# First raw-Bass version of an AdaLN block: windowed attention and routed MoE, pipelined over eight batches with hand-placed semaphores

A Trainium2 kernel in raw Bass, reviewed for correctness before it was run.

## The reference

~~~python
import numpy as np
import jax
import jax.numpy as jnp
def _softmax(x, axis=-1):
    return jax.nn.softmax(x, axis=axis)
def _gelu(x):
    return jax.nn.gelu(x, approximate=True)
def _silu(x):
    return jax.nn.silu(x)
def _sigmoid(x):
    return jax.nn.sigmoid(x)
def _layernorm(x, axis=-1, eps=1e-05):
    m = jnp.mean(x, axis=axis, keepdims=True)
    v = jnp.var(x, axis=axis, keepdims=True)
    return (x - m) / jnp.sqrt(v + eps)
def _scatter_add(tgt, idx, src, axis=0):
    return tgt.at[idx].add(src)
def _segment_sum(src, seg, n):
    return jax.ops.segment_sum(src, seg, n)
kernel_name = 'mk_adaln_d1_jaxref_r8_1dbc68'
def setup_inputs(seed: int=0):
    np.random.seed(seed)
    _w = jnp.asarray
    def _L0_attn_setup():
        import jax, jax.numpy as jnp
        import numpy as np
        D_MODEL = 128
        NUM_HEADS = 16
        HEAD_DIM = D_MODEL // NUM_HEADS
        WINDOW_SIZE = 64
        SCALE = float(np.sqrt(HEAD_DIM))
        key = jax.random.key(seed)
        k1, k2, k3 = jax.random.split(key, 3)
        B, S = (4, 256)
        x = jax.random.normal(k1, (B, S, D_MODEL), dtype=jnp.float32)
        W_qkv = jax.random.normal(k2, (3 * D_MODEL, D_MODEL), dtype=jnp.float32) * (1.0 / np.sqrt(D_MODEL))
        W_o = jax.random.normal(k3, (D_MODEL, D_MODEL), dtype=jnp.float32) * (1.0 / np.sqrt(D_MODEL))
        return {'x': x, 'W_qkv': W_qkv, 'W_o': W_o}
    _L0_attn_in = _L0_attn_setup()
    def _L0_ffn_setup():
        import jax, jax.numpy as jnp
        import numpy as np
        H = 128
        I = 64
        E = 8
        TOPK = 2
        NGROUP = 4
        TOPKG = 2
        SCALE = 1.0
        B, S = (4, 128)
        def _gate(xf, gate_weight, bias):
            T = xf.shape[0]
            logits = xf @ gate_weight.T
            scores = jax.nn.sigmoid(logits)
            scores_for_choice = scores + bias[None, :]
            gsz = E // NGROUP
            grp = scores_for_choice.reshape(T, NGROUP, gsz)
            group_scores = jax.lax.top_k(grp, 2)[0].sum(-1)
            _, group_idx = jax.lax.top_k(group_scores, TOPKG)
            rows = jnp.arange(T)[:, None]
            group_mask = jnp.zeros((T, NGROUP), xf.dtype).at[rows, group_idx].set(1.0)
            score_mask = jnp.broadcast_to(group_mask[:, :, None], (T, NGROUP, gsz)).reshape(T, E)
            tmp_scores = jnp.where(score_mask > 0, scores_for_choice, 0.0)
            _, topk_idx = jax.lax.top_k(tmp_scores, TOPK)
            topk_weight = jnp.take_along_axis(scores, topk_idx, axis=1)
            if TOPK > 1:
                topk_weight = topk_weight / (topk_weight.sum(-1, keepdims=True) + 1e-20)
            topk_weight = topk_weight * SCALE
            return (topk_idx, topk_weight)
        key = jax.random.key(seed)
        k0, k1, k2, k3, k4 = jax.random.split(key, 5)
        return {'hidden_states': jax.random.normal(k0, (B, S, H), jnp.float32), 'gate_weight': jax.random.normal(k1, (E, H), jnp.float32) * (1.0 / np.sqrt(H)), 'e_score_correction_bias': jnp.zeros((E,), jnp.float32), 'gate_proj': jax.random.normal(k2, (E, I, H), jnp.float32) * 0.02, 'up_proj': jax.random.normal(k3, (E, I, H), jnp.float32) * 0.02, 'down_proj': jax.random.normal(k4, (E, H, I), jnp.float32) * 0.02}
    _L0_ffn_in = _L0_ffn_setup()
    _L0_c = _w((lambda *s: np.random.randn(*s).astype(np.float32) * 0.05)(8, 128))
    _L0_wmod = _w((lambda *s: np.random.randn(*s).astype(np.float32) * 0.05)(128, 6 * 128) * 128 ** (-0.5))
    _d = {'L0_attn_x': _L0_attn_in['x'], 'L0_attn_W_qkv': _L0_attn_in['W_qkv'], 'L0_attn_W_o': _L0_attn_in['W_o'], 'L0_ffn_gate_weight': _L0_ffn_in['gate_weight'], 'L0_ffn_e_score_correction_bias': _L0_ffn_in['e_score_correction_bias'], 'L0_ffn_gate_proj': _L0_ffn_in['gate_proj'], 'L0_ffn_up_proj': _L0_ffn_in['up_proj'], 'L0_ffn_down_proj': _L0_ffn_in['down_proj'], 'L0_c': _L0_c, 'L0_wmod': _L0_wmod}
    _x0 = _d['L0_attn_x']
    _d['L0_attn_x'] = jax.random.normal(jax.random.fold_in(jax.random.key(seed), 1), (8, 256, 128), dtype=_x0.dtype)
    del _x0
    return _d
def reference(L0_attn_x, L0_attn_W_qkv, L0_attn_W_o, L0_ffn_gate_weight, L0_ffn_e_score_correction_bias, L0_ffn_gate_proj, L0_ffn_up_proj, L0_ffn_down_proj, L0_c, L0_wmod):
    def _L0_attn_ref(x, W_qkv, W_o):
        import jax, jax.numpy as jnp
        import numpy as np
        D_MODEL = 128
        NUM_HEADS = 16
        HEAD_DIM = D_MODEL // NUM_HEADS
        WINDOW_SIZE = 64
        SCALE = float(np.sqrt(HEAD_DIM))
        B, S, _ = x.shape
        qkv = jnp.einsum('bsd,ed->bse', x, W_qkv)
        qkv = qkv.reshape(B, S, 3, NUM_HEADS, HEAD_DIM)
        qkv = jnp.transpose(qkv, (2, 0, 3, 1, 4))
        Q, K, V = (qkv[0], qkv[1], qkv[2])
        idx = jnp.arange(S)
        half = WINDOW_SIZE // 2
        mask = jnp.abs(idx[:, None] - idx[None, :]) <= half
        scores = jnp.einsum('bhqd,bhkd->bhqk', Q, K) / SCALE
        scores = jnp.where(mask[None, None], scores, -jnp.inf)
        attn = jax.nn.softmax(scores, axis=-1)
        out = jnp.einsum('bhqk,bhkd->bhqd', attn, V)
        out = jnp.transpose(out, (0, 2, 1, 3)).reshape(B, S, D_MODEL)
        return jnp.einsum('bsd,ed->bse', out, W_o)
    def _L0_ffn_ref(hidden_states, gate_weight, e_score_correction_bias, gate_proj, up_proj, down_proj):
        import jax, jax.numpy as jnp
        import numpy as np
        H = 128
        I = 64
        E = 8
        TOPK = 2
        NGROUP = 4
        TOPKG = 2
        SCALE = 1.0
        B, S = (4, 128)
        def _gate(xf, gate_weight, bias):
            T = xf.shape[0]
            logits = xf @ gate_weight.T
            scores = jax.nn.sigmoid(logits)
            scores_for_choice = scores + bias[None, :]
            gsz = E // NGROUP
            grp = scores_for_choice.reshape(T, NGROUP, gsz)
            group_scores = jax.lax.top_k(grp, 2)[0].sum(-1)
            _, group_idx = jax.lax.top_k(group_scores, TOPKG)
            rows = jnp.arange(T)[:, None]
            group_mask = jnp.zeros((T, NGROUP), xf.dtype).at[rows, group_idx].set(1.0)
            score_mask = jnp.broadcast_to(group_mask[:, :, None], (T, NGROUP, gsz)).reshape(T, E)
            tmp_scores = jnp.where(score_mask > 0, scores_for_choice, 0.0)
            _, topk_idx = jax.lax.top_k(tmp_scores, TOPK)
            topk_weight = jnp.take_along_axis(scores, topk_idx, axis=1)
            if TOPK > 1:
                topk_weight = topk_weight / (topk_weight.sum(-1, keepdims=True) + 1e-20)
            topk_weight = topk_weight * SCALE
            return (topk_idx, topk_weight)
        Bv, Sv, Hv = hidden_states.shape
        xf = hidden_states.reshape(-1, Hv).astype(jnp.float32)
        topk_idx, topk_weight = _gate(xf, gate_weight.astype(jnp.float32), e_score_correction_bias.astype(jnp.float32))
        y = jnp.zeros_like(xf)
        for e in range(E):
            combine_w = jnp.where(topk_idx == e, topk_weight, 0.0).sum(-1)
            g = xf @ gate_proj[e].T
            u = xf @ up_proj[e].T
            o = jax.nn.silu(g) * u @ down_proj[e].T
            y = y + combine_w[:, None] * o
        return y.reshape(Bv, Sv, Hv)
    x = L0_attn_x
    mod = (_silu(L0_c) @ L0_wmod).reshape(L0_c.shape[0], 6, 1, -1)
    sa, ca, ga, sb, cb, gb = (mod[:, 0], mod[:, 1], mod[:, 2], mod[:, 3], mod[:, 4], mod[:, 5])
    ga = (2 * (ga >= 0) - 1) * jnp.maximum(jnp.abs(ga), 0.25)
    gb = (2 * (gb >= 0) - 1) * jnp.maximum(jnp.abs(gb), 0.25)
    h = _layernorm(x, axis=-1) * (1 + ca) + sa
    x = x + ga * _L0_attn_ref(h, L0_attn_W_qkv, L0_attn_W_o)
    h = _layernorm(x, axis=-1) * (1 + cb) + sb
    x = x + gb * _L0_ffn_ref(h, L0_ffn_gate_weight, L0_ffn_e_score_correction_bias, L0_ffn_gate_proj, L0_ffn_up_proj, L0_ffn_down_proj)
    return x
_drawn_inputs = setup_inputs
def setup_inputs(seed=0):
    import zlib
    import numpy as np
    out = dict(_drawn_inputs(seed))
    spreads = {'L0_ffn_e_score_correction_bias': (0.0, 0.8)}
    factors = {'L0_ffn_gate_weight': 8.0,
     'L0_ffn_gate_proj': 8.0,
     'L0_ffn_up_proj': 8.0,
     'L0_ffn_down_proj': 8.0}
    for name, (base, spread) in spreads.items():
        noise = np.random.default_rng([zlib.crc32(name.encode()), seed]).standard_normal(out[name].shape)
        drawn = base * np.exp(spread * noise) if base else spread * noise
        out[name] = jnp.asarray(drawn.astype(out[name].dtype))
    for name, factor in factors.items():
        out[name] = (out[name] * factor).astype(out[name].dtype)
    return out
~~~

## The kernel

A first version; none has passed the check yet.

The kernel computes the whole AdaLN layer, with modulation, layernorm, 16-head windowed attention, grouped top-2 routing and eight experts, on five hand-synchronised engines. Each step overlaps attention of batch i with the FFN of batch i-1 and the projections of batch i+1. Scores use PSUM banks 0-3 in two halves and PV sums use banks 4-5, while banks 6 and 7 serve every other product of a step in turn. Softmax maxima come from a transposed reduce, and a matmul against block ones subtracts them inside PSUM.

~~~python
from contextlib import ExitStack
import numpy as np
import concourse.bass as bass
from concourse import mybir
ALU = mybir.AluOpType
ACT = mybir.ActivationFunctionType
AX = mybir.AxisListType
F32 = mybir.dt.float32
F32R = mybir.dt.float32r
BF16 = mybir.dt.bfloat16
B, S, D = 8, 256, 128
H, DH = 16, 8
HALF = 32
KB = 32
NKB = S // KB
WIN = KB + 2 * HALF
G = D // KB
NHG = H // G
BANKKB = 4
SC = BANKKB * WIN
VW = G * DH + G
E, I = 8, 64
NT = S // 128
EI = E * I
NC_ = EI // 128
NG, GSZ = 4, 2
TOPK = TOPKG = 2
EPS = 1e-5
GATE_MIN = 0.25
MASKED = -1e30
BANK = 512
ROUTE = 4 + 4 + 1 + 4 + 4
MODS = 6
SA, CA, GA, SB, CB, GB = range(MODS)
C_ID = 0
C_MASK = C_ID + 128
C_NI = C_MASK + 2 * KB
C_ONES = C_NI + KB
C_BD = C_ONES + 128
C_DEN = C_BD + G * DH
C_LG = C_DEN + G
C_LE = C_LG + NG * NG
C_END = C_LE + E * E
USE_LOOP = False
def constants():
    c = np.zeros((128, C_END), np.float32)
    p = np.arange(128)
    g, r = p // KB, p % KB
    c[:, C_ID:C_ID + 128] = np.eye(128)
    q = np.arange(KB)
    c[:, C_MASK:C_MASK + KB] = np.where(r[:, None] <= q[None], 0.0, MASKED)
    c[:, C_MASK + KB:C_MASK + 2 * KB] = np.where(q[None] <= r[:, None], 0.0, MASKED)
    c[:, C_NI:C_NI + KB] = np.where(r[:, None] == q[None], -1.0, 0.0)
    c[:, C_ONES:C_ONES + 128] = g[:, None] == g[None]
    c[:, C_BD:C_BD + G * DH] = g[:, None] == (np.arange(G * DH) // DH)[None]
    c[:, C_DEN:C_DEN + G] = g[:, None] == np.arange(G)[None]
    c[:, C_LG:C_LG + NG * NG] = (np.arange(NG)[None] < np.arange(NG)[:, None]).reshape(1, -1)
    c[:, C_LE:C_LE + E * E] = (np.arange(E)[None] < np.arange(E)[:, None]).reshape(1, -1)
    return c
def view(ap, dims):
    return bass.AP(ap.tensor, ap.offset, [list(ap.ap[0])] + [list(d) for d in dims])
def program(nc, x, wq, wk, wv, wo, gate_w, bias, w_gate, w_up, w_down, c_t, wmod, consts, out,
            use_loop=USE_LOOP):
    with ExitStack() as ctx:
        def sb(name, shape, dt=F32):
            return ctx.enter_context(nc.sbuf_tensor(name, shape, dt))
        def sem(name):
            return ctx.enter_context(nc.semaphore(name))
        con = sb("con", [128, C_END])
        wq_sb, wk_sb, wv_sb, wo_sb = (sb(n, [128, D]) for n in ("wq_sb", "wk_sb", "wv_sb", "wo_sb"))
        gw_sb = sb("gw_sb", [128, E])
        bias_sb = sb("bias_sb", [128, NT, E])
        wg_sb, wu_sb = sb("wg_sb", [128, EI]), sb("wu_sb", [128, EI])
        wd_sb = sb("wd_sb", [128, NC_, D])
        ct_sb = sb("ct_sb", [128, B])
        wm_sb = sb("wm_sb", [128, MODS * D])
        ct_t, silu2_c, silu_c = (sb(n, [128, B]) for n in ("ct_t", "silu2_c", "silu_c"))
        mod = sb("mod", [128, MODS, B])
        gsign, gabs, gsize = (sb(n, [128, 2, B]) for n in ("gsign", "gabs", "gsize"))
        gates = sb("gates", [128, 2, B])
        gate_row = sb("gate_row", [128, B, 2, D])
        ident_bf = sb("ident_bf", [128, 128], BF16)
        mask_bf = sb("mask_bf", [128, 2, KB], BF16)
        quad_ones = sb("quad_ones", [128, 128], F32R)
        minus_half = sb("minus_half", [128, NT])
        x_sb = sb("x_sb", [128, NT, D])
        stats1, mv1 = sb("stats1", [128, NT, 6]), sb("mv1", [128, NT, 2])
        veps1, rstd1 = sb("veps1", [128, NT]), sb("rstd1", [128, NT])
        xn1 = sb("xn1", [128, NT, D])
        h_t = sb("h_t", [128, S])
        q_pad = sb("q_pad", [128, HALF + S + HALF])
        k_t = sb("k_t", [128, S])
        k_heads = sb("k_heads", [128, NHG, NKB, G, KB])
        h_rep = sb("h_rep", [128, NKB, G, KB])
        v_bd = sb("v_bd", [128, NKB, NHG, VW])
        blkmax = sb("blkmax", [128, 2, 3 * NKB + 2])
        row_max = sb("row_max", [128, NKB])
        shift = sb("shift", [128, 2, HALF + S + HALF], F32R)
        probs = sb("probs", [128, 2, 2 * SC])
        o_t = sb("o_t", [VW, 2, 2 * S])
        rden = sb("rden", [128, NT, H])
        o_n, on_t = sb("o_n", [128, NT, D]), sb("on_t", [128, S])
        wo_g = sb("wo_g", [128, D])
        x_res, x1 = sb("x_res", [128, NT, D]), sb("x1", [128, NT, D])
        stats2, mv2 = sb("stats2", [128, NT, 6]), sb("mv2", [128, NT, 2])
        veps2, rstd2 = sb("veps2", [128, NT]), sb("rstd2", [128, NT])
        xn2 = sb("xn2", [128, NT, D])
        h2_t = sb("h2_t", [128, S])
        ex = sb("ex", [128, NT, E])
        exp1, score, choice = (sb(n, [128, NT, E]) for n in ("exp1", "score", "choice"))
        gsum, grank = sb("gsum", [128, NT, NG]), sb("grank", [128, NT, NG])
        ggt, geq, gtie, gall = (sb(n, [128, NT, NG, NG]) for n in ("ggt", "geq", "gtie", "gall"))
        tmp, rank, wsel, cw = (sb(n, [128, NT, E]) for n in ("tmp", "rank", "wsel", "cw"))
        egt, eeq, etie, eall = (sb(n, [128, NT, E, E]) for n in ("egt", "eeq", "etie", "eall"))
        wsum, wsum2, rsum = (sb(n, [128, NT]) for n in ("wsum", "wsum2", "rsum"))
        tanh_g, gate_a = sb("tanh_g", [128, EI]), sb("gate_a", [128, EI])
        act, act_w = sb("act", [128, NT, EI]), sb("act_w", [128, NT, EI])
        act_t = sb("act_t", [128, NT, NC_, 128])
        y_g, out_sb = sb("y_g", [128, NT, D]), sb("out_sb", [128, NT, D])
        ps = ctx.enter_context(nc.psum_tensor("ps", [128, 8, BANK], F32))
        OB, W0, W1 = 4, 6, 7
        w_loaded, consts_loaded, mod_loaded = sem("w_loaded"), sem("consts_loaded"), sem("mod_loaded")
        zeroed, silu_step, mod_step, consts_made = sem("zeroed"), sem("silu_step"), sem("mod_step"), sem("consts_made")
        dens_made, rank_gt = sem("dens_made"), sem("rank_gt")
        tanh_c_ready, mod_ps, gate_ps, gate_row_ready = (
            sem("tanh_c_ready"), sem("mod_ps"), sem("gate_ps"), sem("gate_row_ready"))
        x_loaded, k_loaded, out_stored = sem("x_loaded"), sem("k_loaded"), sem("out_stored")
        xt_ps, qk_ps, v_ps = sem("xt_ps"), sem("qk_ps"), sem("v_ps")
        scores_ps, shifted_ps, pv_ps = sem("scores_ps"), sem("shifted_ps"), sem("pv_ps")
        ot_ps, ont_ps, wo_ps = sem("ot_ps"), sem("ont_ps"), sem("wo_ps")
        h2t_ps, logits_ps, up_ps, actt_ps, down_ps = (
            sem("h2t_ps"), sem("logits_ps"), sem("up_ps"), sem("actt_ps"), sem("down_ps"))
        ln1_stat, ln1_var, xn1_ready, v_ready = sem("ln1_stat"), sem("ln1_var"), sem("xn1_ready"), sem("v_ready")
        max_step, shift_ready = sem("max_step"), sem("shift_ready")
        rden_ready, on_ready, x1_ready, ln2_stat, ln2_var, xn2_ready = (
            sem("rden_ready"), sem("on_ready"), sem("x1_ready"), sem("ln2_stat"), sem("ln2_var"), sem("xn2_ready"))
        route_step, cw_ready, gate_a_ready, act_ready, yg_ready = (
            sem("route_step"), sem("cw_ready"), sem("gate_a_ready"), sem("act_ready"), sem("yg_ready"))
        h_ready, q_ready, k_ready, probs_ready, o_ready, ont_ready = (
            sem("h_ready"), sem("q_ready"), sem("k_ready"), sem("probs_ready"), sem("o_ready"), sem("ont_ready"))
        h2_ready, ex_ready, tanh_ready, actt_ready = (
            sem("h2_ready"), sem("ex_ready"), sem("tanh_ready"), sem("actt_ready"))
        eps1_step, rstd1_ready, eps2_step, rstd2_ready = (
            sem("eps1_step"), sem("rstd1_ready"), sem("eps2_step"), sem("rstd2_ready"))
        hrep_ready, xres_ready, wog_ready, actw_ready, out_ready = (
            sem("hrep_ready"), sem("xres_ready"), sem("wog_ready"), sem("actw_ready"), sem("out_ready"))
        def wait(eng, s, b, per, k):
            v = b * per + k
            if isinstance(v, int) and v <= 0:
                return
            eng.wait_ge(s, v)
        def steps(eng, step):
            step(0, True, True, False)
            if use_loop:
                with eng.Fori(1, B - 1) as i:
                    step(i, True, True, True)
            else:
                for i in range(1, B - 1):
                    step(i, True, True, True)
            step(B - 1, False, True, True)
            step(B, False, False, True)
        ident = con[:, C_ID:C_ID + 128]
        block = ctx.enter_context(nc.Block())
        @block.sync
        def _(sp):
            def load_x(b):
                return sp.dma_start(x_sb[:], x[bass.ds(b, 1)].rearrange("a (t p) d -> p (a t) d", p=128))\
                         .then_inc(x_loaded, 16)
            def spread_k(b):
                wait(sp, k_ready, b, 1, 1)
                wait(sp, scores_ps, b, NHG, 0)
                for h in range(H):
                    sp.dma_start(k_heads[DH * h:DH * h + DH, h // G, :, h % G, :],
                                 k_t[DH * h:DH * h + DH, :].rearrange("p (b k) -> p b k", b=NKB)).then_inc(k_loaded, 16)
            def step(i, pre, att, ffn):
                if pre:
                    wait(sp, xres_ready, i, 1, 1)
                    wait(sp, xn1_ready, i, NT, NT)
                    load_x(i + 1)
                    spread_k(i + 1)
                if ffn:
                    wait(sp, out_ready, i - 1, 1, 1)
                    sp.dma_start(out[bass.ds(i - 1, 1)].rearrange("a (t p) d -> p (a t) d", p=128),
                                 out_sb[:]).then_inc(out_stored, 16)
            load_x(0)
            for dst, src in ((con, consts),):
                sp.dma_start(dst[:], src).then_inc(consts_loaded, 16)
            for dst, src in ((wq_sb, wq), (wk_sb, wk), (wv_sb, wv), (wo_sb, wo), (gw_sb, gate_w),
                             (bias_sb, bias), (wg_sb, w_gate), (wu_sb, w_up), (wd_sb, w_down)):
                sp.dma_start(dst[:], src).then_inc(w_loaded, 16)
            sp.wait_ge(zeroed, 4)
            spread_k(0)
            steps(sp, step)
            sp.wait_ge(out_stored, 16 * B)
        @block.gpsimd
        def _(pool):
            def norm_scale(b, var, mv, veps, step_done, rs, used, ready):
                wait(pool, var, b, NT, NT)
                nc.gpsimd.tensor_scalar(veps[:], mv[:, :, 1], EPS, None, ALU.add).then_inc(step_done, 1)
                wait(pool, step_done, b, 1, 1)
                wait(pool, used, b, NT, 0)
                nc.gpsimd.tensor_tensor(rs[:], veps[:], minus_half[:], ALU.pow).then_inc(ready, 1)
            def repeat_h(b):
                wait(pool, h_ready, b, 1, 1)
                wait(pool, v_ps, b, 2, 0)
                nc.gpsimd.tensor_copy(h_rep[:], view(h_t[:, 0:1], [[KB, NKB], [0, G], [1, KB]]))\
                  .then_inc(hrep_ready, 1)
            def step(i, pre, att, ffn):
                if att:
                    wait(pool, x_loaded, i, 16, 16)
                    wait(pool, x1_ready, i, 1, 0)
                    nc.gpsimd.tensor_copy(x_res[:], x_sb[:]).then_inc(xres_ready, 1)
                    wait(pool, wo_ps, i, 1, 0)
                    nc.gpsimd.tensor_tensor(
                        wo_g[:], wo_sb[:], gate_row[:, bass.ds(i, 1), 0, :].rearrange("p a d -> p (a d)"),
                        ALU.mult).then_inc(wog_ready, 1)
                if ffn:
                    for t in range(NT):
                        wait(pool, cw_ready, i - 1, 1, 1)
                        wait(pool, act_ready, i - 1, NT, t + 1)
                        wait(pool, actt_ps, i - 1, NT, 0)
                        nc.gpsimd.tensor_tensor(
                            act_w[:, t, :].rearrange("p (e i) -> p e i", e=E),
                            act[:, t, :].rearrange("p (e i) -> p e i", e=E),
                            view(cw[:, t, :], [[1, E], [0, I]]), ALU.mult).then_inc(actw_ready, 1)
                if pre:
                    norm_scale(i + 1, ln1_var, mv1, veps1, eps1_step, rstd1, xn1_ready, rstd1_ready)
                    repeat_h(i + 1)
                if ffn:
                    wait(pool, yg_ready, i - 1, 1, 1)
                    wait(pool, out_stored, i - 1, 16, 0)
                    nc.gpsimd.tensor_tensor(out_sb[:], y_g[:], x1[:], ALU.add).then_inc(out_ready, 1)
                if att:
                    norm_scale(i, ln2_var, mv2, veps2, eps2_step, rstd2, xn2_ready, rstd2_ready)
            nc.gpsimd.memset(minus_half[:], -0.5).then_inc(zeroed, 1)
            nc.gpsimd.memset(k_heads[:], 0.0).then_inc(zeroed, 1)
            nc.gpsimd.memset(q_pad[:], 0.0).then_inc(zeroed, 1)
            nc.gpsimd.memset(v_bd[:], 0.0).then_inc(zeroed, 1)
            pool.wait_ge(zeroed, 4)
            norm_scale(0, ln1_var, mv1, veps1, eps1_step, rstd1, xn1_ready, rstd1_ready)
            repeat_h(0)
            pool.wait_ge(w_loaded, 9 * 16)
            pool.wait_ge(gate_row_ready, 2)
            steps(pool, step)
        @block.scalar
        def _(act_e):
            def project_inputs(b):
                wait(act_e, xt_ps, b, 1, 1)
                wait(act_e, hrep_ready, b, 1, 0)
                nc.scalar.activation(h_t[:], ps[:, W0, 0:S], ACT.Identity,
                                     scale=mod[:, CA, bass.ds(b, 1)],
                                     bias=mod[:, SA, bass.ds(b, 1)]).then_inc(h_ready, 1)
                wait(act_e, qk_ps, b, 1, 1)
                wait(act_e, k_loaded, b, 16 * H, 0)
                nc.scalar.activation(k_t[:], ps[:, W0, S:2 * S], ACT.Copy).then_inc(k_ready, 1)
                wait(act_e, scores_ps, b, NHG, 0)
                nc.scalar.activation(q_pad[:, HALF:HALF + S], ps[:, W0, 0:S], ACT.Copy).then_inc(q_ready, 1)
            def exponentials(i, hg):
                wait(act_e, shifted_ps, i, NHG, hg + 1)
                wait(act_e, pv_ps, i, NHG, hg - 1)
                half = hg % 2
                nc.scalar.activation(probs[:, half, :].rearrange("p (b c) -> p b c", b=2),
                                     ps[:, 2 * half:2 * half + 2, 0:SC], ACT.Exp,
                                     scale=float(DH) ** -0.5).then_inc(probs_ready, 1)
            def keep_o(i, pair):
                wait(act_e, pv_ps, i, NHG, 2 * pair + 2)
                wait(act_e, ot_ps, i, 1, 0)
                nc.scalar.activation(o_t[:, pair, :], ps[0:VW, OB + pair, :], ACT.Copy).then_inc(o_ready, 1)
            def tanh_gate(b, t):
                wait(act_e, up_ps, b, NT, t + 1)
                wait(act_e, gate_a_ready, b, NT, t)
                nc.scalar.activation(tanh_g[:], ps[:, W0, :], ACT.Tanh, scale=0.5).then_inc(tanh_ready, 1)
            def keep_act_t(b, t):
                wait(act_e, actt_ps, b, NT, t + 1)
                nc.scalar.activation(act_t[:, t].rearrange("p c n -> p (c n)"), ps[:, W0 + t, :],
                                     ACT.Copy).then_inc(actt_ready, 1)
            def step(i, pre, att, ffn):
                if ffn:
                    wait(act_e, h2t_ps, i - 1, 1, 1)
                    nc.scalar.activation(h2_t[:], ps[:, W0, 0:S], ACT.Identity,
                                         scale=mod[:, CB, bass.ds(i - 1, 1)],
                                         bias=mod[:, SB, bass.ds(i - 1, 1)]).then_inc(h2_ready, 1)
                    wait(act_e, logits_ps, i - 1, 1, 1)
                    wait(act_e, route_step, i - 1, ROUTE, 0)
                    nc.scalar.activation(ex[:].rearrange("p t e -> p (t e)"), ps[:, W1, 0:NT * E], ACT.Exp,
                                         scale=-1.0).then_inc(ex_ready, 1)
                if att:
                    exponentials(i, 0)
                if ffn:
                    tanh_gate(i - 1, 0)
                if att:
                    exponentials(i, 1)
                if ffn:
                    tanh_gate(i - 1, 1)
                if att:
                    exponentials(i, 2)
                    keep_o(i, 0)
                if ffn:
                    keep_act_t(i - 1, 0)
                if att:
                    exponentials(i, 3)
                if ffn:
                    keep_act_t(i - 1, 1)
                if pre:
                    project_inputs(i + 1)
                if att:
                    keep_o(i, 1)
                    wait(act_e, ont_ps, i, 1, 1)
                    nc.scalar.activation(on_t[:], ps[:, W1, 0:S], ACT.Copy).then_inc(ont_ready, 1)
            act_e.dma_start(ct_sb[:], c_t).then_inc(mod_loaded, 16)
            act_e.dma_start(wm_sb[:], wmod).then_inc(mod_loaded, 16)
            nc.scalar.preload_act_table(ACT.Exp)
            act_e.wait_ge(mod_loaded, 32)
            nc.scalar.activation(ct_t[:], ct_sb[:], ACT.Tanh, scale=0.5).then_inc(tanh_c_ready, 1)
            act_e.wait_ge(mod_step, 6)
            act_e.wait_ge(zeroed, 4)
            project_inputs(0)
            for half in range(2):
                act_e.wait_ge(gate_ps, 2)
                nc.scalar.activation(gate_row[:, 4 * half:4 * half + 4].rearrange("p b w d -> p (b w d)"),
                                     ps[:, 2 * half:2 * half + 2, :].rearrange("p b c -> p (b c)"),
                                     ACT.Copy).then_inc(gate_row_ready, 1)
            steps(act_e, step)
        @block.tensor
        def _(pe):
            def transpose_norm(b, xn, ready, done):
                wait(pe, ready, b, NT, NT)
                for t in range(NT):
                    last = nc.tensor.transpose(ps[:, W0, t * 128:(t + 1) * 128], xn[:, t, :], ident)
                last.then_inc(done, 1)
            def transpose_x(b):
                wait(pe, v_ready, b, 2, 0)
                wait(pe, actt_ready, b - 2, NT, 1)
                transpose_norm(b, xn1, xn1_ready, xt_ps)
            def project_qk(b):
                wait(pe, h_ready, b, 1, 1)
                nc.tensor.matmul(ps[:, W0, 0:S], wq_sb[:], h_t[:], start=True, stop=True)
                nc.tensor.matmul(ps[:, W0, S:2 * S], wk_sb[:], h_t[:], start=True, stop=True)\
                  .then_inc(qk_ps, 1)
            def project_v(b, half):
                if half == 0:
                    wait(pe, hrep_ready, b, 1, 1)
                    wait(pe, k_ready, b, 1, 1)
                    wait(pe, q_ready, b, 1, 1)
                else:
                    wait(pe, v_ready, b, 2, 1)
                for j in range(BANKKB):
                    kb = half * BANKKB + j
                    last = nc.tensor.matmul(ps[:, W0, j * D:(j + 1) * D],
                                            h_rep[:, kb].rearrange("p g k -> p (g k)"), wv_sb[:],
                                            start=True, stop=True)
                last.then_inc(v_ps, 1)
            def scores(i, hg):
                half = hg % 2
                if hg == 0:
                    wait(pe, k_loaded, i, 16 * H, 16 * H)
                    wait(pe, q_ready, i, 1, 1)
                wait(pe, probs_ready, i, NHG, hg - 1)
                for kb in range(NKB):
                    bank, j = 2 * half + kb // BANKKB, kb % BANKKB
                    nc.tensor.matmul(ps[:, bank, j * WIN:(j + 1) * WIN],
                                     k_heads[:, hg, kb].rearrange("p g k -> p (g k)"),
                                     q_pad[:, kb * KB:kb * KB + WIN],
                                     start=(j == 0), stop=False, skip_group_check=True)
                for bank in (2 * half, 2 * half + 1):
                    last = nc.tensor.matmul(
                        view(ps[:, bank, 0:1], [[WIN, BANKKB], [2 * KB, 2], [1, KB]]), ident_bf[:],
                        view(mask_bf[:, 0, 0:1], [[0, BANKKB], [KB, 2], [1, KB]]),
                        start=False, stop=False, skip_group_check=True)
                last.then_inc(scores_ps, 1)
            def subtract_max(i, hg):
                half = hg % 2
                wait(pe, shift_ready, i, NHG, hg + 1)
                for j in range(2):
                    last = nc.tensor.matmul(
                        ps[:, 2 * half + j, 0:SC], quad_ones[:],
                        view(shift[:, half, j * BANKKB * KB:j * BANKKB * KB + 1], [[KB, BANKKB], [1, WIN]]),
                        start=False, stop=True, skip_group_check=True)
                last.then_inc(shifted_ps, 1)
            def weigh_values(i, hg):
                half = hg % 2
                wait(pe, probs_ready, i, NHG, hg + 1)
                if hg == 0:
                    wait(pe, v_ready, i, 2, 2)
                if half == 0:
                    wait(pe, o_ready, i - 1, 2, hg // 2 + 1)
                for kb in range(NKB):
                    lo, hi = max(0, (kb - 1) * KB), min(S, (kb + 2) * KB)
                    at = kb * WIN + lo - (kb - 1) * KB
                    last = nc.tensor.matmul(ps[0:VW, OB + hg // 2, half * S + lo:half * S + hi],
                                            v_bd[:, kb, hg, :], probs[:, half, at:at + hi - lo],
                                            start=(half == 0 and kb == 0), stop=(kb == NKB - 1),
                                            skip_group_check=True)
                last.then_inc(pv_ps, 1)
            def logits(b):
                wait(pe, h2_ready, b, 1, 1)
                wait(pe, x1_ready, b, 1, 1)
                for t in range(NT):
                    last = nc.tensor.matmul(ps[:, W1, t * E:(t + 1) * E], h2_t[:, t * 128:(t + 1) * 128],
                                            gw_sb[:], start=True, stop=True)
                last.then_inc(logits_ps, 1)
            def up(b, t):
                if t == 0:
                    wait(pe, ex_ready, b, 1, 1)
                else:
                    wait(pe, act_ready, b, NT, t)
                h2 = h2_t[:, t * 128:(t + 1) * 128]
                nc.tensor.matmul(ps[:, W0, :], h2, wg_sb[:], start=True, stop=True)
                nc.tensor.matmul(ps[:, W1, :], h2, wu_sb[:], start=True, stop=True).then_inc(up_ps, 1)
            def transpose_act(b, t):
                wait(pe, actw_ready, b, NT, t + 1)
                wait(pe, act_ready, b, NT, NT)
                for c in range(NC_):
                    last = nc.tensor.transpose(ps[:, W0 + t, c * 128:(c + 1) * 128],
                                               act_w[:, t, c * 128:(c + 1) * 128], ident)
                last.then_inc(actt_ps, 1)
            def down(b):
                wait(pe, actt_ready, b, NT, NT)
                for t in range(NT):
                    for c in range(NC_):
                        last = nc.tensor.matmul(ps[:, W1, t * D:(t + 1) * D], act_t[:, t, c, :],
                                                wd_sb[:, c, :], start=(c == 0), stop=(c == NC_ - 1))
                last.then_inc(down_ps, 1)
            def transpose_o(i):
                wait(pe, o_ready, i, 2, 2)
                wait(pe, yg_ready, i - 1, 1, 1)
                for t in range(NT):
                    for hg in range(NHG):
                        at = (t * NHG + hg) * VW
                        q0 = (hg % 2) * S + t * 128
                        last = nc.tensor.transpose(ps[:, W1, at:at + VW], o_t[:, hg // 2, q0:q0 + 128],
                                                   con[0:VW, C_ID:C_ID + VW])
                last.then_inc(ot_ps, 1)
            def transpose_on(i):
                wait(pe, on_ready, i, NT, NT)
                for t in range(NT):
                    last = nc.tensor.transpose(ps[:, W1, t * 128:(t + 1) * 128], o_n[:, t, :], ident)
                last.then_inc(ont_ps, 1)
            def output_projection(i):
                wait(pe, ont_ready, i, 1, 1)
                wait(pe, wog_ready, i, 1, 1)
                for t in range(NT):
                    last = nc.tensor.matmul(ps[:, W1, t * D:(t + 1) * D], on_t[:, t * 128:(t + 1) * 128],
                                            wo_g[:], start=True, stop=True)
                last.then_inc(wo_ps, 1)
            def step(i, pre, att, ffn):
                if att:
                    scores(i, 0)
                if ffn:
                    if pre:
                        wait(pe, v_ready, i, 2, 2)
                    transpose_norm(i - 1, xn2, xn2_ready, h2t_ps)
                if att:
                    scores(i, 1)
                if ffn:
                    logits(i - 1)
                if att:
                    subtract_max(i, 0)
                if ffn:
                    up(i - 1, 0)
                if att:
                    weigh_values(i, 0)
                    scores(i, 2)
                    subtract_max(i, 1)
                if ffn:
                    up(i - 1, 1)
                if att:
                    weigh_values(i, 1)
                    scores(i, 3)
                    subtract_max(i, 2)
                if ffn:
                    transpose_act(i - 1, 0)
                if att:
                    weigh_values(i, 2)
                    subtract_max(i, 3)
                if ffn:
                    transpose_act(i - 1, 1)
                if pre:
                    transpose_x(i + 1)
                if att:
                    weigh_values(i, 3)
                if ffn:
                    down(i - 1)
                if pre:
                    project_qk(i + 1)
                if att:
                    transpose_o(i)
                if pre:
                    project_v(i + 1, 0)
                if att:
                    transpose_on(i)
                if pre:
                    project_v(i + 1, 1)
                if att:
                    output_projection(i)
            pe.wait_ge(silu_step, 2)
            pe.wait_ge(mod_loaded, 32)
            for j in range(MODS):
                last = nc.tensor.matmul(ps[:, W0, j * B:(j + 1) * B], wm_sb[:, j * D:(j + 1) * D], silu_c[:],
                                        start=True, stop=True)
            last.then_inc(mod_ps, 1)
            pe.wait_ge(mod_step, 1)
            pe.wait_ge(consts_loaded, 16)
            transpose_x(0)
            pe.wait_ge(w_loaded, 9 * 16)
            project_qk(0)
            pe.wait_ge(mod_step, 6)
            for b in range(B):
                for w in range(2):
                    n = 2 * b + w
                    last = nc.tensor.matmul(ps[:, n // 4, (n % 4) * D:(n % 4 + 1) * D],
                                            view(gates[:, w, b:b + 1], [[0, 128]]), ident,
                                            start=True, stop=True)
                    if n == 8 or n == 15:
                        last.then_inc(gate_ps, 1)
            project_v(0, 0)
            project_v(0, 1)
            pe.wait_ge(gate_row_ready, 2)
            pe.wait_ge(consts_made, 5)
            steps(pe, step)
        @block.vector
        def _(dve):
            def norm_stats(b, xs, stats, stat, mv, var):
                for t in range(NT):
                    nc.vector.bn_stats(stats[:, t, :], xs[:, t, :]).then_inc(stat, 1)
                wait(dve, stat, b, NT, NT)
                for t in range(NT):
                    nc.vector.bn_aggr(mv[:, t, :], stats[:, t, :]).then_inc(var, 1)
            def normalise(b, xs, mv, rs, rs_ready, xn, ready):
                wait(dve, rs_ready, b, 1, 1)
                for t in range(NT):
                    nc.vector.tensor_scalar(xn[:, t, :], xs[:, t, :], mv[:, t, 0:1], rs[:, t:t + 1],
                                            ALU.subtract, ALU.mult).then_inc(ready, 1)
            def norm1(b):
                wait(dve, x_loaded, b, 16, 16)
                norm_stats(b, x_sb, stats1, ln1_stat, mv1, ln1_var)
            def norm1_apply(b):
                wait(dve, xt_ps, b, 1, 0)
                normalise(b, x_sb, mv1, rstd1, rstd1_ready, xn1, xn1_ready)
            def keep_v(b, half):
                wait(dve, v_ps, b, 2, half + 1)
                wait(dve, pv_ps, b, NHG, 0)
                nc.vector.tensor_tensor(
                    view(v_bd[:, half * BANKKB, 0, 0:1], [[VW, BANKKB * NHG], [1, G * DH]]),
                    view(ps[:, W0, 0:1], [[G * DH, BANKKB * NHG], [1, G * DH]]),
                    view(con[:, C_BD:C_BD + 1], [[0, BANKKB * NHG], [1, G * DH]]), ALU.mult).then_inc(v_ready, 1)
            def find_max(i, hg):
                half = hg % 2
                wait(dve, scores_ps, i, NHG, hg + 1)
                nc.vector.tensor_reduce(
                    blkmax[:, half, 1:1 + 3 * NKB],
                    view(ps[:, 2 * half, 0:1], [[BANK, 2], [KB, 3 * BANKKB], [1, KB]]),
                    AX.X, ALU.max, apply_transpose=True).then_inc(max_step, 1)
                wait(dve, max_step, i, 2 * NHG, 2 * hg + 1)
                nc.vector.tensor_reduce(row_max[:], view(blkmax[:, half, 0:1], [[3, NKB], [2, 3]]),
                                        AX.X, ALU.max).then_inc(max_step, 1)
                wait(dve, max_step, i, 2 * NHG, 2 * hg + 2)
                wait(dve, shifted_ps, i, NHG, hg - 1)
                nc.vector.tensor_tensor(
                    shift[:, half, HALF:HALF + S].rearrange("p (b q) -> p b q", b=NKB),
                    view(row_max[:], [[1, NKB], [0, KB]]),
                    view(con[:, C_NI:C_NI + 1], [[0, NKB], [1, KB]]), ALU.mult).then_inc(shift_ready, 1)
            def route(b):
                wait(dve, ex_ready, b, 1, 1)
                wait(dve, actw_ready, b, NT, 0)
                n = [0]
                def then(ins):
                    n[0] += 1
                    ins.then_inc(route_step, 1)
                    wait(dve, route_step, b, ROUTE, n[0])
                def before(dst_gt, dst_eq, dst_tie, dst_all, dst_rank, v, count, tie):
                    mine = view(v[:], [[count, NT], [1, count], [0, count]])
                    other = view(v[:], [[count, NT], [0, count], [1, count]])
                    nc.vector.tensor_tensor(dst_gt[:], other, mine, ALU.is_gt).then_inc(rank_gt, 1)
                    then(nc.vector.tensor_tensor(dst_eq[:], other, mine, ALU.is_equal))
                    then(nc.vector.tensor_tensor(
                        dst_tie[:].rearrange("p t a b -> p t (a b)"), dst_eq[:].rearrange("p t a b -> p t (a b)"),
                        view(con[:, tie:tie + 1], [[0, NT], [1, count * count]]), ALU.mult))
                    dve.wait_ge(rank_gt, b * 2 + (1 if count == NG else 2))
                    then(nc.vector.tensor_tensor(dst_all[:], dst_gt[:], dst_tie[:], ALU.add))
                    then(nc.vector.tensor_reduce(dst_rank[:].rearrange("p t a -> p (t a)"),
                                                 dst_all[:].rearrange("p t a b -> p (t a) b"), AX.X, ALU.add))
                flat = "p t e -> p (t e)"
                then(nc.vector.tensor_scalar(exp1[:], ex[:], 1.0, None, ALU.add))
                then(nc.vector.reciprocal(score[:], exp1[:]))
                then(nc.vector.tensor_tensor(choice[:], score[:], bias_sb[:], ALU.add))
                then(nc.vector.tensor_tensor(gsum[:], choice[:, :, 0::2], choice[:, :, 1::2], ALU.add))
                before(ggt, geq, gtie, gall, grank, gsum, NG, C_LG)
                then(nc.vector.scalar_tensor_tensor(
                    out=tmp[:].rearrange("p t (g e) -> p (t g) e", e=GSZ),
                    in0=view(grank[:], [[1, NT * NG], [0, GSZ]]), scalar=TOPKG - 0.5,
                    in1=choice[:].rearrange("p t (g e) -> p (t g) e", e=GSZ), op0=ALU.is_lt, op1=ALU.mult))
                before(egt, eeq, etie, eall, rank, tmp, E, C_LE)
                then(nc.vector.scalar_tensor_tensor(
                    out=wsel[:].rearrange(flat), in0=rank[:].rearrange(flat), scalar=TOPK - 0.5,
                    in1=score[:].rearrange(flat), op0=ALU.is_lt, op1=ALU.mult))
                then(nc.vector.tensor_reduce(wsum[:], wsel[:], AX.X, ALU.add))
                then(nc.vector.tensor_scalar(wsum2[:], wsum[:], 1e-20, 2.0, ALU.add, ALU.mult))
                then(nc.vector.reciprocal(rsum[:], wsum2[:]))
                nc.vector.tensor_tensor(cw[:], wsel[:], view(rsum[:], [[1, NT], [0, E]]), ALU.mult)\
                  .then_inc(cw_ready, 1)
                assert n[0] == ROUTE
            def activate(b, t):
                wait(dve, tanh_ready, b, NT, t + 1)
                nc.vector.scalar_tensor_tensor(out=gate_a[:], in0=tanh_g[:], scalar=1.0, in1=ps[:, W0, :],
                                               op0=ALU.add, op1=ALU.mult).then_inc(gate_a_ready, 1)
                wait(dve, gate_a_ready, b, NT, t + 1)
                wait(dve, actw_ready, b, NT, 0)
                nc.vector.tensor_tensor(act[:, t, :], gate_a[:], ps[:, W1, :], ALU.mult).then_inc(act_ready, 1)
            def step(i, pre, att, ffn):
                if att:
                    find_max(i, 0)
                    find_max(i, 1)
                if ffn:
                    route(i - 1)
                    activate(i - 1, 0)
                if att:
                    find_max(i, 2)
                if ffn:
                    activate(i - 1, 1)
                if pre:
                    norm1(i + 1)
                if att:
                    find_max(i, 3)
                if pre:
                    norm1_apply(i + 1)
                if ffn:
                    wait(dve, down_ps, i - 1, 1, 1)
                    wait(dve, out_ready, i - 1, 1, 0)
                    nc.vector.tensor_tensor(
                        y_g[:], ps[:, W1, 0:NT * D].rearrange("p (t d) -> p t d", t=NT),
                        view(gate_row[:, bass.ds(i - 1, 1), 1, :], [[0, NT], [1, D]]), ALU.mult)\
                      .then_inc(yg_ready, 1)
                if att:
                    wait(dve, ot_ps, i, 1, 1)
                    nc.vector.reciprocal(
                        rden[:].rearrange("p t (a g) -> p (t a) g", g=G),
                        view(ps[:, W1, G * DH:G * DH + 1], [[VW, NT * NHG], [1, G]])).then_inc(rden_ready, 1)
                if pre:
                    keep_v(i + 1, 0)
                if att:
                    wait(dve, rden_ready, i, 1, 1)
                    for t in range(NT):
                        nc.vector.tensor_tensor(
                            o_n[:, t, :].rearrange("p (a g d) -> p a g d", a=NHG, g=G),
                            view(ps[:, W1, t * NHG * VW:t * NHG * VW + 1], [[VW, NHG], [DH, G], [1, DH]]),
                            view(rden[:, t, 0:1], [[G, NHG], [1, G], [0, DH]]), ALU.mult).then_inc(on_ready, 1)
                if pre:
                    keep_v(i + 1, 1)
                if att:
                    wait(dve, wo_ps, i, 1, 1)
                    wait(dve, xres_ready, i, 1, 1)
                    wait(dve, out_ready, i, 1, 0)
                    nc.vector.tensor_tensor(x1[:], ps[:, W1, 0:NT * D].rearrange("p (t d) -> p t d", t=NT),
                                            x_res[:], ALU.add).then_inc(x1_ready, 1)
                    wait(dve, x1_ready, i, 1, 1)
                    norm_stats(i, x1, stats2, ln2_stat, mv2, ln2_var)
                    wait(dve, h2t_ps, i, 1, 0)
                    normalise(i, x1, mv2, rstd2, rstd2_ready, xn2, xn2_ready)
            dve.memset(blkmax[:], -3e38).then_inc(consts_made, 1)
            dve.memset(shift[:].bitcast(F32), 0.0).then_inc(consts_made, 1)
            norm1(0)
            dve.wait_ge(tanh_c_ready, 1)
            nc.vector.scalar_tensor_tensor(out=silu2_c[:], in0=ct_t[:], scalar=1.0, in1=ct_sb[:],
                                           op0=ALU.add, op1=ALU.mult).then_inc(silu_step, 1)
            dve.wait_ge(silu_step, 1)
            nc.vector.tensor_scalar(silu_c[:], silu2_c[:], 0.5, None, ALU.mult).then_inc(silu_step, 1)
            norm1_apply(0)
            dve.wait_ge(mod_ps, 1)
            nc.vector.tensor_copy(mod[:].rearrange("p m b -> p (m b)"), ps[:, W0, 0:MODS * B]).then_inc(mod_step, 1)
            dve.wait_ge(mod_step, 1)
            nc.vector.tensor_scalar(mod[:, CA::3, :], mod[:, CA::3, :], 1.0, None, ALU.add).then_inc(mod_step, 1)
            nc.vector.tensor_scalar(gsign[:], mod[:, GA::3, :], 0.0, 2.0, ALU.is_ge, ALU.mult).then_inc(mod_step, 1)
            nc.vector.scalar_tensor_tensor(out=gabs[:], in0=mod[:, GA::3, :], scalar=-1.0, in1=mod[:, GA::3, :],
                                           op0=ALU.mult, op1=ALU.max).then_inc(mod_step, 1)
            dve.wait_ge(mod_step, 4)
            nc.vector.tensor_scalar(gsize[:], gabs[:], GATE_MIN, None, ALU.max).then_inc(mod_step, 1)
            dve.wait_ge(mod_step, 5)
            nc.vector.scalar_tensor_tensor(out=gates[:], in0=gsign[:], scalar=-1.0, in1=gsize[:],
                                           op0=ALU.add, op1=ALU.mult).then_inc(mod_step, 1)
            dve.wait_ge(consts_loaded, 16)
            nc.vector.tensor_copy(ident_bf[:], ident).then_inc(consts_made, 1)
            nc.vector.tensor_copy(mask_bf[:].rearrange("p a q -> p (a q)"),
                                  con[:, C_MASK:C_MASK + 2 * KB]).then_inc(consts_made, 1)
            nc.vector.tensor_copy(quad_ones[:], con[:, C_ONES:C_ONES + 128]).then_inc(consts_made, 1)
            dve.wait_ge(zeroed, 4)
            nc.vector.tensor_copy(view(v_bd[:, 0, 0, G * DH:G * DH + 1], [[VW, NKB * NHG], [1, G]]),
                                  view(con[:, C_DEN:C_DEN + 1], [[0, NKB * NHG], [1, G]])).then_inc(dens_made, 1)
            keep_v(0, 0)
            keep_v(0, 1)
            dve.wait_ge(dens_made, 1)
            steps(dve, step)
def launch_inputs(a):
    t = np.ascontiguousarray
    wqkv = a["L0_attn_W_qkv"]
    up = lambda w: t(w.reshape(EI, D).T)
    return {
        "x": t(a["L0_attn_x"]),
        "wq": t(wqkv[0:D].T), "wk": t(wqkv[D:2 * D].T), "wv": t(wqkv[2 * D:3 * D].T),
        "wo": t(a["L0_attn_W_o"].T),
        "gate_w": t(a["L0_ffn_gate_weight"].T),
        "bias": t(np.broadcast_to(a["L0_ffn_e_score_correction_bias"], (128, NT, E))),
        "w_gate": up(a["L0_ffn_gate_proj"]), "w_up": up(a["L0_ffn_up_proj"]),
        "w_down": t(a["L0_ffn_down_proj"].transpose(0, 2, 1).reshape(NC_, 128, D).transpose(1, 0, 2)),
        "c_t": t(a["L0_c"].T), "wmod": t(a["L0_wmod"]),
        "consts": constants(),
    }
def kernel(**inputs):
    import concourse.bacc as bacc
    from concourse.bass_utils import run_bass_kernel_spmd
    nc = bacc.Bacc("TRN2", target_bir_lowering=False, num_devices=1)
    arrays = launch_inputs({k: np.asarray(v) for k, v in inputs.items()})
    aps = {k: nc.dram_tensor(k, v.shape, F32, kind="ExternalInput").ap() for k, v in arrays.items()}
    out = nc.dram_tensor("out", (B, S, D), F32, kind="ExternalOutput").ap()
    program(nc, out=out, **aps)
    return run_bass_kernel_spmd(nc, [arrays], core_ids=[0]).results[0]["out"]
~~~

## The check

The check is the build for the chip, then a run in the instruction-level simulator with its race detector on. The run must end, and the outputs must be finite and agree with the reference within bounds. The ways it can end:

A. it passes
B. a data race: two accesses to the same memory (SBUF, PSUM or DRAM) that nothing orders, a PSUM bank conflict among them
C. a semaphore race: a wait that different increments can meet, or an increment or clear that is not ordered with a wait and can change what the wait sees
D. deadlock or hang: instructions wait on each other for ever, whether the build finds the cycle, the simulator stops, or the run times out
E. NaN or inf turns up in an output or on the way
F. wrong values: finite, but they differ from the reference by more than the check allows
G. a read of memory that was never written or still holds another tile's data, or an access out of bounds
H. the build refuses the kernel: no space, an operand or instruction that the hardware rules do not allow, or a check of the builder such as low-precision accumulation
I. the chip stops the program with an error

## The review, before the run

**Semaphore totals.**
- `w_loaded` gets nine DMAs and is waited at 144. `mod_loaded` is waited at 32, `zeroed` at 4 and `consts_made` at 5.
- `k_loaded` gets 16 DMAs per batch and is only waited at multiples of 256. `k_t` is not rewritten before the previous 256 have arrived.
- `ROUTE` is 17, which matches the `then` calls. `rank_gt` rises by two per batch.
- Negative counts in the first steps are skipped by `if isinstance(v, int) and v <= 0`.

**Deadlock.** Step i was walked on all engines. P18 `transpose_x` needs D8, which needs the Pool `norm_scale` after `act_w`. `transpose_o` needs `keep_o(i, 1)`, which follows `project_inputs(i + 1)`, which needs `project_qk`. No cycle was found. Steps 7 and 8 ask for no count above the totals.

**Banks 0-5.**
- `scores` waits `probs_ready` at 4i+hg-1, the last reader of that half.
- `shift` is rewritten only after `shifted_ps` for hg-2.
- Banks 4-5 wait `o_ready` before `start=True`, so the cleared bits belong to a finished group.
- In the score banks only j==0 starts. Later windows overwrite where bits are clear, then the mask and shift accumulate.

**Bank 7 (W1).** The chain is logits, `ex`, `up`, `act`, `transpose_act(1)`, `down`, `y_g`, `transpose_o`, `o_n`, `on_t`, output projection, `x1`. Each link has an explicit wait on the previous reader.

**Bank 6 (W0), the doubtful place.** The last user of a step is `keep_v(i+1, 1)`, a VectorE read of `ps[:, W0, ...]`. The next writer is `transpose_norm(i - 1, xn2, ...)` in the next step. PE guards it with `if pre: wait(pe, v_ready, i, 2, 2)`.
- Steps 1 to 6 have `pre` true and are closed.
- Step 7 is `step(B - 1, False, True, True)`: `pre` is false, although `project_v(7, 1)` and `keep_v(7, 1)` ran in step 6.
- PE therefore never waits for `v_ready >= 16` before writing W0. That wait comes only in `weigh_values(7, 0)`, after the transpose, logits and `up(6, 0)` have used the bank.
- The condition should be `att`. Step 8 alone must omit it, since 18 is never reached.

The remaining wait is `xn2_ready >= 14`, raised by VectorE instructions issued after `keep_v(7, 1)`. Nothing on VectorE waits for `v_ready`. `wo_ps` and `h2t_ps` do not descend from that read, and `x1_ready` and `rstd2_ready` reach back to it only through later VectorE instructions.

The order thus rests on a later VectorE increment vouching for an earlier VectorE instruction. Elsewhere the code avoids that assumption: `dens_made`, `rank_gt` and the separate `k_ready` and `q_ready` waits all exist to cover individual instructions. If the detector credits an increment only to its own instruction, this is a PSUM read/write race on bank 6. If it accepts in-order completion, the place is safe.

**Same-engine reuse.** `row_max` is read by the shift multiply and rewritten by the next reduce without a wait on `shift_ready`. This is a VectorE write-after-read with the wait on `max_step` for the next transposed reduce in between, and probably accepted.

**SBUF reuse.** `x_sb`, `h_t`, `h_rep`, `k_heads`, `v_bd`, `act_w`, `cw`, `x1`, `y_g` and `out_sb` each have a wait on their previous reader, directly or through a chain.

**Uninitialised reads.** `q_pad` edges, `shift` edges, `blkmax` columns 0 and 25, and the zeros of `k_heads` are all set first.

**Values.** The block-max view 3·qb+{0,2,4} picks the right three blocks. Mask halves match |diff| <= 32. The factor 2 in `wsum2` cancels the missing half in the tanh form of silu. Ties go to the lower index, and masked experts compete as 0, as in the reference. Float32r rounding of the maximum cancels in softmax.

**Build.** There is some risk in `apply_transpose=True`, in the float32r operand zeroed through an F32 bitcast, and in the unequal view ranks in `subtract_max`.

The least trusted place is the `if pre:` guard before `transpose_norm(i - 1, ...)`.

A 0.37, B 0.41, C 0.04, D 0.02, E 0.01, F 0.05, G 0.01, H 0.08, I 0.01

Forecast: B

## The result

The version passed the check.

## Why

The check passed, so every place below was either ordered or accepted by the detector on this run. No earlier version or run with a part left out is shown, so the reasons come from the code.

**Bank W0 from step 6 into step 7.** This is the place the review trusted least. In step 6, PE runs `project_v(7, 1)` and VectorE runs `keep_v(7, 1)`, which reads `ps[:, W0, ...]` and raises `v_ready` to 16. In `step(B - 1, False, True, True)`, the guard `if pre: wait(pe, v_ready, i, 2, 2)` is skipped.

PE then writes W0 in `transpose_norm(i - 1, xn2, xn2_ready, h2t_ps)` after waiting for `xn2_ready` to reach 6·2+2 = 14. Those increments come from `normalise(i, x1, ...)` in VectorE's step 6. Between `keep_v(7, 1)` and that call, VectorE issues the `x1` add, two `bn_stats` and two `bn_aggr`. It then waits for `rstd2_ready`, which Pool raises only after `ln2_var`. The old read is therefore many VectorE instructions behind the increment that frees the bank.

No explicit wait for 16 on `v_ready` comes before that write, so VectorE's in-order execution carries the order. The pass shows that the detector did not object.

**PE relies on the same principle throughout.** In `scores`, only the last mask matmul carries `last.then_inc(scores_ps, 1)`, yet ScalarE rewrites `q_pad` and SP rewrites `k_heads` on that count. The Trainium skill's "TensorE: Matmul & The Clock Gate" says matmuls start and end in program order. Putting the increment on a key-query matmul before the last of them would have let `find_max` read the score banks too soon.

**The guard itself.** `v_ready` ends at 2·8 = 16. Step 8 with an unconditional wait would ask for 18 and hang (not run).

**Bank W1.** Each user waits for the previous reader: `x1_ready` before `logits`, `ex_ready` before `up`, `act_ready` before `transpose_act`, `actt_ready` before `down`, `yg_ready` before `transpose_o`, `on_ready` before `transpose_on`, `ont_ready` before the projection. Dropping `wait(pe, yg_ready, i - 1, 1, 1)` would let `transpose_o` overwrite the sums that `y_g` reads.

**Accumulation groups.** In `scores`, only `j == 0` starts each bank, and in `weigh_values` only `half == 0 and kb == 0`. By the Trainium skill's "PSUM — Partial Sum Buffer", a start clears the written bits of the whole bank in the quadrants written. A start per window would make the later mask and shift matmuls overwrite earlier windows. A start on the odd half would lose nothing, because PE issues all of the even half's matmuls first and a start clears bits, not data; it is not needed, because the even half's start already cleared the odd half's bits.

**Shared DMA semaphores.** `k_loaded` takes 16 transfers per batch and is waited at multiples of 256. The next batch's transfers need a `k_ready` that ScalarE gives only after the previous 256. No later transfer can fill an earlier count.

**Values.** Block maxima for query block qb sit at 3qb, 3qb+2 and 3qb+4, which `[[3, NKB], [2, 3]]` reads. Columns 0 and 25 keep -3e38. The factor 2 in `wsum2` supplies the half that `(tanh + 1) * g` leaves out.

The evidence does not give the size of the numeric margin.

## On a chip

The simulator pass leaves open whether the step 7 write of W0 could ever meet the `keep_v(7, 1)` read on a chip, where two engines in one bank and quadrant at the same time raise an error. The Trainium skill's "PSUM — Partial Sum Buffer" describes VectorE's queue as strict FIFO, and the code puts several awaited VectorE and Pool instructions in between, which makes a collision unlikely; no chip run is shown. The real accuracy of the activation tables against the check's bounds is also not shown.

## The review in hindsight

The review forecast B and the version passed. Its main facts about W0 were right: `pre` is false in step 7, and nothing before that write waits for `v_ready` at 16. One detail was wrong: `logits`, which it lists among the users of that bank, writes W1. It even stated the saving condition: "If it accepts in-order completion, the place is safe."

The step that went wrong was "Elsewhere the code avoids that assumption". That was supported with `dens_made`, `rank_gt` and the split `k_ready` and `q_ready`, and not checked against PE. Nearly every PE helper issues several matmuls and increments only on `last`. In `scores`, the mask matmul that increments reads neither `k_heads` nor `q_pad`, yet its count frees both for rewriting.

On VectorE the review had itself called the `row_max` reuse "probably accepted"; its only guard is a wait on `max_step` for a VectorE instruction later than the read. These places made acceptance of in-order execution the likelier reading.

The deadlock paragraph uses labels such as "P18" and "D8" that are never defined, so a reader cannot check it.

## What to carry to other kernels

When a wait seems to be missing, find the increment that does gate the access and see whether it sits on a compute instruction that its engine issued after the compute access in doubt. Then look for other places in the same kernel that need the same in-order assumption, such as one increment on the last of a group of matmuls; if they are everywhere, a forecast of a race must explain why they are accepted. This does not extend to a VectorE read of a value that VectorE has just written: that needs a wait on a chip, and this kernel places one, as with `max_step` and `route_step`. Check guards in the first and last steps of a pipeline by number: the wait may be skipped one step early, and an unconditional one may ask for a count that is never reached.
